# A change to a kernel

A Trainium2 kernel in raw Bass. Each change is traced through the code before it is run; then its result is given, and at the end why.

## The inputs

From the reference program:

~~~python
kernel_name = 'mk_seq_postln_d1_jaxref_r4_80ed1f'
_drawn_inputs = setup_inputs
def setup_inputs(seed: int=0):
    np.random.seed(seed)
    _w = jnp.asarray
    def _L0_attn_setup():
        import jax, jax.numpy as jnp
        import numpy as np
        N_HEADS = 16
        WINDOW = 128
        EPS = 1e-06
        NEG_INF = -1e+30
        def _l2norm(t):
            n = jnp.sqrt(jnp.sum(t * t, axis=-1, keepdims=True))
            return t / jnp.maximum(n, EPS)
        key = jax.random.key(seed)
        ks = jax.random.split(key, 5)
        B, T, D = (2, 512, 256)
        scale = 1.0 / np.sqrt(D)
        return {'x': jax.random.normal(ks[0], (B, T, D), dtype=jnp.float32), 'Wq': jax.random.normal(ks[1], (D, D), dtype=jnp.float32) * scale, 'Wk': jax.random.normal(ks[2], (D, D), dtype=jnp.float32) * scale, 'Wv': jax.random.normal(ks[3], (D, D), dtype=jnp.float32) * scale, 'Wo': jax.random.normal(ks[4], (D, D), dtype=jnp.float32) * scale}
    _L0_attn_in = _L0_attn_setup()
    def _L0_ffn_setup():
        import jax, jax.numpy as jnp
        import numpy as np
        def _binarize(w):
            alpha = jax.lax.stop_gradient(jnp.mean(jnp.abs(w), axis=1, keepdims=True))
            bw = alpha * jnp.sign(w)
            return w + jax.lax.stop_gradient(bw - w)
        key = jax.random.key(seed)
        k1, k2, k3, k4, k5 = jax.random.split(key, 5)
        D, H = (256, 1024)
        x = jax.random.normal(k1, (64, 196, D), dtype=jnp.float32)
        w1 = jax.random.normal(k2, (H, D), dtype=jnp.float32) * 0.02
        b1 = jax.random.normal(k3, (H,), dtype=jnp.float32) * 0.02
        w2 = jax.random.normal(k4, (D, H), dtype=jnp.float32) * 0.02
        b2 = jax.random.normal(k5, (D,), dtype=jnp.float32) * 0.02
        return {'x': x, 'w1': w1, 'b1': b1, 'w2': w2, 'b2': b2}
    _L0_ffn_in = _L0_ffn_setup()
    _d = {'L0_attn_x': _L0_attn_in['x'], 'L0_attn_Wq': _L0_attn_in['Wq'], 'L0_attn_Wk': _L0_attn_in['Wk'], 'L0_attn_Wv': _L0_attn_in['Wv'], 'L0_attn_Wo': _L0_attn_in['Wo'], 'L0_ffn_w1': _L0_ffn_in['w1'], 'L0_ffn_b1': _L0_ffn_in['b1'], 'L0_ffn_w2': _L0_ffn_in['w2'], 'L0_ffn_b2': _L0_ffn_in['b2']}
    _x0 = _d['L0_attn_x']
    _d['L0_attn_x'] = jax.random.normal(jax.random.fold_in(jax.random.key(seed), 1), (1, 4096, 256), dtype=_x0.dtype)
    del _x0
    return _d
def setup_inputs(seed=0):
    import zlib
    import numpy as np
    out = dict(_drawn_inputs(seed))
    spreads = {}
    factors = {'L0_ffn_b1': 8.0, 'L0_ffn_b2': 2.923}
    for name, (base, spread) in spreads.items():
        noise = np.random.default_rng([zlib.crc32(name.encode()), seed]).standard_normal(out[name].shape)
        drawn = base * np.exp(spread * noise) if base else spread * noise
        out[name] = jnp.asarray(drawn.astype(out[name].dtype))
    for name, factor in factors.items():
        out[name] = (out[name] * factor).astype(out[name].dtype)
    return out
~~~

## The kernel

This version passes the check below. Parts that the changes do not touch are left out, as marked.

~~~python
import math
from contextlib import ExitStack
import numpy as np
import concourse.bass as bass
from concourse import mybir
F32 = mybir.dt.float32
F16 = mybir.dt.float16
I32 = mybir.dt.int32
ALU = mybir.AluOpType
ACT = mybir.ActivationFunctionType
AX = mybir.AxisListType
P = 128
D = 256
DC = D // P
T = 4096
NB = T // P
H = 16
HD = D // H
XS = 4
CH = 4
NC = H // CH
HID = 1024
HC = HID // P
GB = 4
NG = NB // GB
LATE = 5
Y_SCALE = 2.0 ** 11
NORM_EPS = 1e-6
LN_EPS = 1e-5
QK_SCALE = 2.0 ** 10
FADE_ZERO = 72
SLOPES = [2.0 ** (-8.0 * h / (H - 1)) for h in range(H)]
NORM_OPS = 6
WARM = 8
WARM_AGAIN = 14
WARM_BETWEEN = 6
OWN_AT, NEAR_AT = (2, 3, 4, 5), (0, 1)
def head_of(c, hp, t):
    return CH * c + 2 * t + hp
SLOTS = [head_of(c, hp, t) for c in range(NC) for hp in range(2) for t in range(2)]
WO_SLOTS = [SLOTS[CH * (2 * half + k) + m] for k in range(DC) for m in range(CH) for half in range(2)]
def slope_parts(h):
    slope = float(np.float32(SLOPES[h]))
    unit = 2.0 ** (math.floor(math.log2(slope)) - 14)
    high = math.floor(slope / unit) * unit
    return high, slope - high
HIDDEN_BANKS = (2, 3, 4, 5, 6, 2, 3, 4, 7, 5, 6, 2, 3, 4, 7, 5)
FIRST_BANKS = (0, 2, 3, 4, 5, 6, 2, 3)
FIRST_BY_ACT = (1, 3, 5, 6, 7)
def hidden_bank(n, k, par):
    return FIRST_BANKS[k] if isinstance(n, int) and n == 0 else HIDDEN_BANKS[par * HC + k]
def high_count(n, k):
    if isinstance(n, int) and n == 0:
        return FIRST_BY_ACT.index(k) + 1
    return len(FIRST_BY_ACT) + n * HC - HC + k + 1
def bank_age(at):
    before = HIDDEN_BANKS + HIDDEN_BANKS[:at]
    return next(n for n in range(1, len(before) + 1) if before[-n] == HIDDEN_BANKS[at])
def count(sem_engine, sem, value):
    if isinstance(value, int) and value <= 0:
        return
    sem_engine.wait_ge(sem, value)
def norm_base(i, next3):
    return (i + 3) * NORM_OPS if next3 else NB * NORM_OPS + (i - NB + 3) * (NORM_OPS - 1) - 1
def norm_columns(next3, ln):
    return slice(0 if next3 else 2 * H, 2 * H + 1 if ln else 2 * H)
def build(nc, x, xT, wqkvT, woT, w1, w1T, b1c, w2T, b2, out):
    with ExitStack() as ctx:
        def sb(name, shape, dt=F32):
            return ctx.enter_context(nc.sbuf_tensor(name, shape, dt))
        def sem(name):
            return ctx.enter_context(nc.semaphore(name))
# ... lines 73 to 97 left out
        ss = sb("ss", [P, 2 * H])
        half = sb("half", [P, 2 * H + 1])
        lnx = sb("lnx", [P, 2 * H + 1])
        nt_a = sb("nt_a", [P, 2 * H + 1])
        nt_b = sb("nt_b", [P, 2 * H + 1])
        rnorm = sb("rnorm", [P, 2 * H + 1])
# ... lines 104 to 108 left out
        turned = sb("turned", [P, H, 2 * HD])
        rden = sb("rden", [P, H])
# ... lines 111 to 113 left out
        mv = sb("mv", [P, 2])
# ... lines 115 to 127 left out
        h_unscale = sb("h_unscale", [P, 1])
        z = sb("z", [P, GB, D])
        resid_group = resid[:].rearrange("p (g b) d -> p g b d", b=GB)
        zstats = sb("zstats", [P, 6])
        last_stats = sb("last_stats", [P, 2, 6])
        zmv = sb("zmv", [P, 2, GB, 2])
        zrstd = sb("zrstd", [P, 2, GB])
        shift = sb("shift", [P, 2 * GB])
        fifth_shift = sb("fifth_shift", [P, 2])
        eps = sb("eps", [P, 1])
        ps = ctx.enter_context(nc.psum_tensor("ps", [P, 8, 512], F32))
        QK, VO, SC, OT = (0, 2), 1, 3, 7
        ZBANKS, LAST_ZBANKS = (0, 1, 0, 1), (0, 1, 2, 3)
        LAST_HALVES = 3, 4
        turned_at, bound_at, mean_at = ps[0:1, SC + 3, 0:P], ps[:, SC + 3, P:P + 1], ps[:, VO, 0:D]
        x_in = [sem(f"x_in_{n}") for n in range(XS)]
        wqk_in = [sem(f"wqk_in_{k}") for k in range(DC)]
        wv_in, wo_in = sem("wv_in"), sem("wo_in")
        first_resid = [sem("first_resid_pair"), sem("second_resid_pair")]
        w2_in, w1t_in, bias_in = sem("w2_in"), sem("w1t_in"), sem("bias_in")
        w1_in = sem("w1_in")
        consts = sem("consts")
        id_zero, idx_made, layout = sem("id_zero"), sem("idx_made"), sem("layout")
        id_made = sem("id_made")
        fade_made = sem("fade_made")
        qkproj_done, sq_done, ss_done, newton, qkn_done = (
            sem(n) for n in ("qkproj_done", "sq_done", "ss_done", "newton", "qkn_done"))
        first_high, first_low = sem("first_high"), sem("first_low")
# ... lines 156 to 158 left out
        v_done, v_ready = sem("v_done"), sem("v_ready")
        s_done, exp_done, cut_ready = sem("s_done"), sem("exp_done"), sem("cut_ready")
        pv_done, sums_turned = sem("pv_done"), sem("sums_turned")
        rden_done, onorm_done = sem("rden_done"), sem("onorm_done")
        ot_ready, wo_done = sem("ot_ready"), sem("wo_done")
        resid_done, stats_done, aggr_done, ln_seed = (
            sem(n) for n in ("resid_done", "stats_done", "aggr_done", "ln_seed"))
# ... lines 166 to 185 left out
        def _(sp):
            def load_block(n, slot):
                count(sp, v_done, n - XS + 1)
                sp.dma_start(xt[:, slot], xT[n]).then_inc(x_in[slot], 16)
                sp.dma_start(resid[:, n, :], x[n]).then_inc(x_in[slot], 16)
# ... lines 191 to 235 left out
            for s in range(XS):
                cols = slice(s * HID // XS, s * HID // XS + HID // XS)
                turn_parts(NB - 3 * XS + s, s)
                load_block(NB - 2 * XS + s, s)
                sp.dma_start(w1_t[:, :, cols], w1T[:, :, cols]).then_inc(w1t_in, 16)
            for s in range(XS):
                rows = slice(s * HC // XS, s * HC // XS + HC // XS)
# ... lines 243 to 245 left out
            def turn_y(n, par):
                low, used = n * GB + GB, n * HC - HC
                if not isinstance(n, int):
                    low, used = sp.to_reg(low), sp.to_reg(used)
                sp.wait_ge(wv_in, 16)
                sp.wait_ge(ylo_done, low)
                count(sp, h_done, used if not isinstance(n, int) or n > 1 else 0)
                sp.dma_start_transpose(yT[:, par].rearrange("p a k b t -> p (a k b) t"),
                                       yparts[:, par].rearrange("p a k b t -> p (a k b t)")).then_inc(y_in[par], 16)
# ... lines 255 to 259 left out
            def store_group(g, par):
                sp.wait_ge(z_ready, g * GB + GB)
                sp.dma_start(out[g], resid_group[:, g]).then_inc(stored[par], 16)
# ... lines 263 to 281 left out
        def _(pe):
            def scores(i, c, par, slot, both):
# ... lines 284 to 290 left out
                if c == 0:
                    pe.wait_ge(qk_in[par], turned)
                    if slot == 0:
                        count(pe, again_in, again)
# ... lines 295 to 309 left out
            def weighted_sum(q, c, slot, near=True):
# ... lines 311 to 319 left out
                for n in range(2 if near else 1):
                    for m in range(CH):
                        if n == 0:
                            v, p = faded[:, 0, slot, CH * c + m, :], prob[:, OWN_AT[slot], CH * c + m, :]
                        else:
                            v, p = faded[:, 1, (slot + 1) % XS, CH * c + m, :], prob[:, NEAR_AT[(slot + 1) % 2], CH * c + m, :]
                        mm = nc.tensor.matmul(ps[32 * m:32 * m + HD + 1, OT, P * c:P * c + P], v, p,
                                              start=(n == 0), stop=(n == 1 or not near))
                if c == NC - 1:
                    mm.then_inc(pv_done, 1)
            def project_qk(n, slot):
                pe.wait_ge(x_in[slot], (n - slot) * (32 // XS) + 16)
                count(pe, qkn_done, n - 1)
                for k in range(DC):
                    mm = nc.tensor.matmul(ps[:, QK[slot % 2], :], xt[:, slot, k, :], wqkv[:, k, 0:2 * D],
                                          start=(k == 0), stop=(k == DC - 1))
                mm.then_inc(qkproj_done, 1)
            def project_v(n, slot):
                count(pe, v_ready, n)
                for k in range(DC):
                    mm = nc.tensor.matmul(ps[:, VO, 0:D], xt[:, slot, k, :], wqkv[:, k, 2 * D:3 * D],
                                          start=(k == 0), stop=(k == DC - 1))
                mm.then_inc(v_done, 1)
            def project_out(q, par):
                pe.wait_ge(ot_ready, q + 1)
                pe.wait_ge(sums_turned, q + 2)
                for k in range(DC):
                    mm = nc.tensor.matmul(ps[:, OT, D * par:D * par + D], oT[:, par, k, :], wo[:, k, :],
                                          start=(k == 0), stop=(k == DC - 1))
                mm.then_inc(wo_done, 1)
            def project_late(q):
                pe.wait_ge(ot_ready, q + 1)
                pe.wait_ge(v_ready, NB)
                count(pe, resid_done, q if q > NB - 4 else 0)
                for k in range(DC):
                    mm = nc.tensor.matmul(ps[:, VO, D:2 * D], oT[:, q % 2, k, :], wo[:, k, :],
                                          start=(k == 0), stop=(k == DC - 1))
                mm.then_inc(wo_done, 1)
            def step(i, slot, out=True, pv=True, next1=True, next3=True, both=True, early=False,
                     amid=None, before_values=None, behind=None):
                par = slot % 2
                scores(i, 0, par, slot, both)
                scores(i, 1, par, slot, both)
                if amid:
                    amid()
                if next3:
                    project_qk(i + 3, (slot + 3) % XS)
                if out:
                    project_out(i - 4, par)
                if before_values:
                    before_values()
                if next1 and not early:
                    project_v(i + 1, (slot + 1) % XS)
                scores(i, 2, par, slot, both)
                scores(i, 3, par, slot, both)
                if early:
                    project_v(i + 1, (slot + 1) % XS)
                if behind:
                    behind()
                if pv:
                    for c in range(NC):
                        weighted_sum(i - 2, c, (slot - 2) % XS)
            def keep_warm(times, bank):
                for n in range(times):
                    nc.tensor.matmul(ps[:, bank, 0:P], mean_ones[:], mean_ones[:], start=True, stop=True)
# ... lines 385 to 406 left out
            def turn_bound():
                pe.wait_ge(bound_done, 1)
                pe.wait_ge(exp_done, NB * NC)
                nc.tensor.transpose(turned_at, bound1[:], id32[:]).then_inc(bound_turned, 1)
            def spread_bound():
                pe.wait_ge(bound_max_done, 1)
                nc.tensor.matmul(bound_at, mean_ones[0:1, :], bound_max[:], start=True, stop=True).then_inc(bound_all, 1)
            def hidden(n, k, par):
# ... lines 415 to 424 left out
                elif isinstance(n, int) and n == 1:
                    used = FIRST_BANKS + HIDDEN_BANKS[HC:HC + k]
                    if bank in used:
                        pe.wait_ge(hlo_done, max(at for at, b in enumerate(used) if b == bank) + 1)
                    else:
                        pe.wait_ge(sums_turned, NB)
# ... lines 431 to 438 left out
            def first_hidden():
                pe.wait_ge(sgn_ready, 4)
                hidden(0, 0, 0)
            def means():
                pe.wait_ge(w2_summed, 3)
                pe.wait_ge(v_ready, NB)
                nc.tensor.matmul(mean_at, mean_ones[:], w2_sum[:], start=True, stop=True).then_inc(means_done, 1)
# ... lines 446 to 465 left out
            def group_step(g, par):
                for b in range(GB):
                    hidden(g + 1, 2 * b, 1 - par)
                    hidden(g + 1, 2 * b + 1, 1 - par)
                    second(g, b, par)
# ... lines 471 to 510 left out
        def _(act):
            def squares(n, par):
                act.wait_ge(qkproj_done, n + 1)
                count(act, ss_done, n)
                nc.scalar.activation(sq[:], ps[:, QK[par], :], ACT.Square, scale=1.0 / QK_SCALE).then_inc(sq_done, 1)
            def root(half_, ln_, y, done, base, seeded):
                act.wait_ge(done, base + seeded)
                nc.scalar.activation(ln_, half_, ACT.Ln, scale=-2.0).then_inc(done, 1)
                act.wait_ge(done, base + seeded + 1)
                nc.scalar.activation(y, ln_, ACT.Exp, scale=-0.5).then_inc(done, 1)
            def high_halves(n, par, first=False, again=False):
                act.wait_ge(qkn_done, n + 1)
                count(act, qk_in[par], 8 * (n - 2 - par) + 16 if not isinstance(n, int) or n >= 2 else 0)
                if again:
                    count(act, again_in, (n - 2) * (16 // XS))
                src = qkn[:, par, :].rearrange("p (h d) -> p h d", d=HD)
                made = nc.scalar.activation(parts[:, par, 0:H, 0, :], src[:, 0:H, :], ACT.Copy)
                if first:
                    made.then_inc(first_high, 1)
                nc.scalar.activation(parts[:, par, H:2 * H, 0:2, :],
                                     src[:, H:2 * H, :].unsqueeze(2).to_broadcast([P, H, 2, HD]),
                                     ACT.Copy).then_inc(hi_done, 1)
            def double(n, par):
                done = n + 1
                if not isinstance(n, int):
                    done = act.to_reg(done)
                act.wait_ge(lo_done, done)
                nc.scalar.activation(parts[:, par, 0:H, 2:4, :], parts[:, par, 0:H, 0:2, :],
                                     ACT.Copy).then_inc(parts_ready, 1)
            def step(i, slot, next2=True, next3=True, ln=True, both=True, norm=True, high_first=False,
                     squares_first=False, doubled=True, before_rows=None, amid=None, tail=None):
                par = slot % 2
                own, near = OWN_AT[slot], NEAR_AT[par]
                at = slice(near, own + 1, own - near)
                def exps(c):
                    act.wait_ge(s_done, i * NC + c + 1)
                    if c == 0:
                        count(act, pv_done, i - 2)
                    banks = ps[:, SC + 2 * (c % 2):SC + 2 * (c % 2) + 2, :]
                    if both:
                        to = prob[:, at, CH * c:CH * c + CH, :].rearrange("p s h q -> p h s q")
                        scored = banks.rearrange("p b (t s q) -> p (b t) s q", t=2, s=2)
                    else:
                        to = prob[:, own, CH * c:CH * c + CH, :]
                        scored = banks.rearrange("p b (t q) -> p (b t) q", t=2)[:, :, P:2 * P]
                    nc.scalar.activation(to, scored, ACT.Exp, scale=QK_SCALE ** -2).then_inc(exp_done, 1)
                if high_first:
                    high_halves(i + 2, par, again=slot == 0)
                exps(0)
                exps(1)
                if next2 and not high_first and not squares_first:
                    high_halves(i + 2, par, again=slot == 0)
                if next3:
                    squares(i + 3, 1 - par)
                if before_rows:
                    before_rows()
                if squares_first:
                    high_halves(i + 2, par, again=slot == 0)
                if amid:
                    amid()
                exps(2)
                exps(3)
                if norm and (next3 or ln):
                    norm_of(i, next3, ln)
                if next2 and doubled:
                    double(i + 2, par)
                if tail:
                    tail()
            def norm_of(i, next3, ln):
                base, cols = norm_base(i, next3), norm_columns(next3, ln)
                if not next3:
                    act.wait_ge(ln_seed, i - 3)
                root(half[:, cols], lnx[:, cols], rnorm[:, cols], newton, base, 1)
            def signs2(quarter):
                rows = slice(quarter * HC // GB, quarter * HC // GB + HC // GB)
                act.wait_ge(w2_in, 16)
                nc.scalar.activation(sgn2[:, rows, :], w2_t[:, rows, :], ACT.Sign).then_inc(sgn_ready, 1)
            def signs1(quarter):
                cols = slice(quarter * HID // GB, quarter * HID // GB + HID // GB)
                act.wait_ge(w1t_in, 16 * XS)
                nc.scalar.activation(sgn1[:, :, cols], w1_t[:, :, cols], ACT.Sign).then_inc(sgn_ready, 1)
            nc.scalar.preload_act_table_set("natural_log_exp_and_others")
            act.wait_ge(layout, 4)
            nc.scalar.activation(fade_parts[:], fade_parts[:], ACT.Exp, scale=-1.0).then_inc(fade_made, 1)
            squares(0, 0)
# ... lines 596 to 609 left out
            def high_y(n, b, par):
                act.wait_ge(y_done, n * GB + b + 1)
                count(act, y_in[par], (n - par) * 8)
                nc.scalar.activation(yparts[:, par, 0, :, b, :], resid4[:, n * GB + b, :, :], ACT.Copy).then_inc(yhi_done, 1)
            def gelu_of(n, k, par):
                act.wait_ge(h_done, n * HC + k + 1)
                bank = ps[:, hidden_bank(n, k, par), :]
                nc.scalar.activation(bank, bank, ACT.Gelu, bias=bias1[:, k:k + 1],
                                     scale=alpha1[:, k:k + 1]).then_inc(gelu_done, 1)
            def high_hidden(n, k, par):
                act.wait_ge(gelu_done, n * HC + k + 1)
                nc.scalar.activation(hid[par][:, 0, k, :], ps[:, hidden_bank(n, k, par), :], ACT.Copy,
                                     scale=h_scale[:]).then_inc(hhi_done, 1)
# ... lines 623 to 637 left out
            def high_pair():
                high_y(1, 2, 1)
                high_y(1, 3, 1)
            def last_signs():
                signs2(2)
                signs2(3)
# ... lines 644 to 674 left out
            def end_rows(n, rows, shifts, scales):
                act.wait_ge(end_root, n + 1)
                for b, m in enumerate(rows):
                    nc.scalar.activation(resid[:, m, :], resid[:, m, :], ACT.Identity, bias=shifts[:, b:b + 1],
                                         scale=scales[:, b:b + 1]).then_inc(rows_by_act, 1)
# ... lines 680 to 684 left out
        def _(dve):
            def rsqrt_seed(s, half_, eps, op, done, scale=1.0):
                nc.vector.tensor_scalar(half_, s, eps, -0.5 / scale ** 2, op, ALU.mult).then_inc(done, 1)
            def rsqrt_round(half_, a, b, y, done, base):
                dve.wait_ge(done, base + 3)
                nc.vector.tensor_tensor(a, half_, y, ALU.mult).then_inc(done, 1)
                dve.wait_ge(done, base + 4)
                nc.vector.tensor_tensor(b, a, y, ALU.mult).then_inc(done, 1)
                dve.wait_ge(done, base + 5)
                nc.vector.scalar_tensor_tensor(out=y, in0=b, scalar=1.5, in1=y, op0=ALU.add,
                                               op1=ALU.mult).then_inc(done, 1)
            def turn_sums(q):
                dve.wait_ge(pv_done, q + 1)
                count(dve, onorm_done, q)
                nc.vector.transpose(turned[:].rearrange("p b d -> p (b d)"), ps[:, OT, :]).then_inc(sums_turned, 1)
            def scale_sums(q, par):
                dve.wait_ge(sums_turned, q + 1)
                nc.vector.reciprocal(rden[:], turned[:, :, HD]).then_inc(rden_done, 1)
                dve.wait_ge(rden_done, q + 1)
                count(dve, ot_ready, q)
                nc.vector.tensor_tensor(otok[:].rearrange("p b a d -> p a b d"),
                                        turned[:, :, 0:HD].rearrange("p (a b) d -> p a b d", a=2),
                                        rden[:].rearrange("p (a b) -> p a b", a=2).unsqueeze(3).to_broadcast(
                                            [P, 2, H // 2, HD]),
                                        ALU.mult).then_inc(onorm_done, 1)
                dve.wait_ge(onorm_done, q + 1)
                count(dve, wo_done, q - 1)
                nc.vector.transpose(oT[:, par].rearrange("p k t -> p (k t)"),
                                    otok[:].rearrange("p b a d -> p (b a d)")).then_inc(ot_ready, 1)
            def outputs(q):
                turn_sums(q)
                scale_sums(q, q % 2)
            def add_output(q, par=0, late=False):
                if isinstance(q, int) and q == 0:
                    dve.wait_ge(first_resid[0], 16 * 2)
                dve.wait_ge(wo_done, q + 1)
                added = ps[:, VO, D:2 * D] if late else ps[:, OT, D * par:D * par + D]
                nc.vector.tensor_tensor(resid[:, q, :], resid[:, q, :], added, ALU.add).then_inc(resid_done, 1)
            def row_stats(n, to):
                dve.wait_ge(consts, 2)
                dve.wait_ge(resid_done, n + 1)
                count(dve, aggr_done, n)
                nc.vector.bn_stats(stats[:], resid[:, n, :]).then_inc(stats_done, 1)
                dve.wait_ge(consts, 2)
                dve.wait_ge(stats_done, n + 1)
                count(dve, y_done, n if to is mv else 0)
                nc.vector.bn_aggr(to[:], stats[:]).then_inc(aggr_done, 1)
            def double(n, par):
                dve.wait_ge(lo_done, n + 1)
                nc.vector.tensor_copy(parts[:, par, 0:H, 2:4, :],
                                      parts[:, par, 0:H, 0:2, :]).then_inc(parts_ready, 1)
            def split_keys(n):
                dve.wait_ge(hi_done, n + 1)
                nc.vector.tensor_tensor(parts[:, n, H:2 * H, 2:4, :],
                                        qkn[:, n, D:2 * D].rearrange("p (h d) -> p h d", d=HD).unsqueeze(2).to_broadcast(
                                            [P, H, 2, HD]),
                                        parts[:, n, H:2 * H, 0:2, :], ALU.subtract).then_inc(first_low, 1)
                double(n, n)
            def fade_values(n, slot):
                dve.wait_ge(v_done, n + 1)
                count(dve, pv_done, n - 3)
                v = ps[:, VO, 0:D].rearrange("p (h d) -> p h d", d=HD)
                nc.vector.tensor_tensor(faded[:, :, slot, :, 0:HD], v.unsqueeze(1).to_broadcast([P, 2, H, HD]),
                                        fade[:].unsqueeze(3).to_broadcast([P, 2, H, HD]), ALU.mult).then_inc(v_ready, 1)
            def sums_of(n, ln):
                base = norm_base(n - 3, True)
                dve.wait_ge(sq_done, n + 1)
                count(dve, newton, base - NORM_OPS + 1)
                nc.vector.tensor_reduce(ss[:], sq[:].rearrange("p (h d) -> p h d", d=HD), AX.X, ALU.add).then_inc(ss_done, 1)
                dve.wait_ge(ss_done, n + 1)
                count(dve, qkn_done, n)
                if ln:
                    dve.wait_ge(ln_seed, n - 6)
                rsqrt_seed(ss[:], half[:, 0:2 * H], (NORM_EPS / QK_SCALE) ** 2, ALU.max, newton)
            def round_of(i, next3, ln):
                cols = norm_columns(next3, ln)
                rsqrt_round(half[:, cols], nt_a[:, cols], nt_b[:, cols], rnorm[:, cols], newton, norm_base(i, next3))
            def normalise_rows(n, par):
                dve.wait_ge(newton, norm_base(n - 3, True) + NORM_OPS)
                count(dve, lo_done, n - 1)
                nc.vector.tensor_tensor(qkn[:, par, :].rearrange("p (h d) -> p h d", d=HD),
                                        ps[:, QK[par], :].rearrange("p (h d) -> p h d", d=HD),
                                        rnorm[:, 0:2 * H].unsqueeze(2).to_broadcast([P, 2 * H, HD]),
                                        ALU.mult).then_inc(qkn_done, 1)
            def y_row(n, next3):
                dve.wait_ge(consts, 2)
                dve.wait_ge(newton, norm_base(n + 4, next3) + NORM_OPS)
                nc.vector.tensor_scalar(resid[:, n, :], resid[:, n, :], mv[:, 0:1],
                                        rnorm[:, 2 * H:2 * H + 1], ALU.subtract, ALU.mult).then_inc(y_done, 1)
            def layer_norm(n):
                row_stats(n, mv)
                dve.wait_ge(aggr_done, n + 1)
                rsqrt_seed(mv[:, 1:2], half[:, 2 * H:2 * H + 1], LN_EPS, ALU.add, ln_seed, Y_SCALE)
            def step(i, slot, prev_ln=True, ln=True, prev3=True, next1=True, next2=True, next3=True,
                     aside=None, late=None):
                par = slot % 2
                turn_sums(i - 3)
                if prev3:
                    round_of(i - 1, True, prev_ln)
                    normalise_rows(i + 2, par)
                scale_sums(i - 3, 1 - par)
                add_output(i - 4, par)
                if aside:
                    aside()
                if next1 and not next3:
                    fade_values(i + 1, (slot + 1) % XS)
                if not prev3 and prev_ln:
                    round_of(i - 1, False, True)
                if prev_ln:
                    y_row(i - 5, prev3)
                if ln:
                    layer_norm(i - 4)
                if next3:
                    sums_of(i + 3, ln)
                    fade_values(i + 1, (slot + 1) % XS)
                if late:
                    late()
            nc.vector.memset(mean_ones[:], 1.0 / HID).then_inc(layout, 1)
            nc.vector.memset(eps[:], LN_EPS * Y_SCALE ** 2)
            for n, h in enumerate(SLOTS):
                for part, slope in enumerate(slope_parts(h)):
                    made = nc.vector.memset(slope_of[:, part, n:n + 1], slope)
            made.then_inc(layout, 1)
            nc.vector.memset(ps[:, OT, :], 0.0).then_inc(consts, 1)
            nc.vector.memset(ps[:, SC:SC + 4, :], 0.0)
            dve.wait_ge(idx_made, 1)
            nc.vector.tensor_copy(idx[:], idx_i[:]).then_inc(idx_made, 1)
            dve.wait_ge(idx_made, 2)
# ... lines 813 to 826 left out
            def abs_w2(first, last):
                cols = slice(first, last)
                dve.wait_ge(w2_in, 16)
                nc.vector.tensor_reduce(w2_sum[:, cols], w2_t[:, :, cols].rearrange("p k d -> p d k"), AX.X, ALU.add,
                                        apply_absolute_value=True).then_inc(w2_summed, 1)
            def abs_w1(first, last):
                rows = slice(first, last)
                dve.wait_ge(w1_in, 16 * XS)
                nc.vector.tensor_reduce(alpha1[:, rows], w1_nat[:, rows, :], AX.X, ALU.add,
                                        apply_absolute_value=True).then_inc(abs_done, 1)
            def take_bound():
                dve.wait_ge(bound_turned, 1)
                nc.vector.tensor_reduce(bound_max[:], turned_at, AX.X, ALU.max).then_inc(bound_max_done, 1)
            sums_of(0, False)
            round_of(-3, True, False)
            normalise_rows(0, 0)
            sums_of(1, False)
            split_keys(0)
            round_of(-2, True, False)
            normalise_rows(1, 1)
            dve.wait_ge(first_low, 1)
            sums_of(2, False)
            split_keys(1)
            round_of(-1, True, False)
            normalise_rows(2, 0)
            dve.wait_ge(first_low, 2)
            fade_values(0, 0)
            abs_w2(0, P)
            sums_of(3, False)
            double(2, 0)
            fade_values(1, 1)
            round_of(0, True, False)
            normalise_rows(3, 1)
            fade_values(2, 2)
            sums_of(4, False)
            double(3, 1)
            round_of(1, True, False)
            normalise_rows(4, 0)
            abs_w2(P, P + P // 2)
            sums_of(5, False)
            double(4, 0)
            round_of(2, True, False)
            outputs(0)
            normalise_rows(5, 1)
            fade_values(3, 3)
            sums_of(6, False)
            fade_values(4, 0)
            double(5, 1)
            step(4, 0, prev_ln=False)
            dve.wait_ge(first_resid[1], 16 * 2)
            with dve.Fori(0, (NB - 12) // XS) as t:
                for n in range(XS):
                    step(t * XS + 5 + n, (n + 1) % XS)
            def bound_rows():
                dve.wait_ge(abs_done, 2)
                nc.vector.scalar_tensor_tensor(out=bound[:], in0=bias1[:], scalar=-1.0, in1=alpha1[:], op0=ALU.mult,
                                               op1=ALU.add).then_inc(abs_done, 1)
                nc.vector.tensor_tensor(hpos[:], bias1[:], alpha1[:], ALU.add).then_inc(abs_done, 1)
                dve.wait_ge(abs_done, 4)
                nc.vector.tensor_tensor(bound[:], bound[:], hpos[:], ALU.max).then_inc(abs_done, 1)
                nc.vector.tensor_scalar(alpha1[:], alpha1[:], 1.0 / (D * Y_SCALE), None, ALU.mult).then_inc(abs_done, 1)
                dve.wait_ge(abs_done, 6)
                nc.vector.tensor_reduce(bound1[:], bound[:], AX.X, ALU.max).then_inc(bound_done, 1)
            def scale_bound():
                dve.wait_ge(bound_all, 1)
                nc.vector.tensor_scalar(bound1[:], bound_at, 1e-30 / HID, HID * 2.0 ** -14, ALU.max, ALU.mult).then_inc(abs_done, 1)
            def hidden_scales():
                dve.wait_ge(abs_done, 7)
                nc.vector.reciprocal(h_scale[:], bound1[:]).then_inc(abs_done, 1)
                dve.wait_ge(abs_done, 8)
                nc.vector.tensor_scalar(h_scale[:].bitcast(I32), h_scale[:].bitcast(I32), 0x7F800000, None,
                                        ALU.bitwise_and).then_inc(abs_done, 1)
                dve.wait_ge(abs_done, 9)
                nc.vector.tensor_scalar(h_unscale[:].bitcast(I32), h_scale[:].bitcast(I32), -1.0, float(254 << 23),
                                        ALU.mult, ALU.add).then_inc(abs_done, 1)
            def keep_means():
                dve.wait_ge(means_done, 1)
                nc.vector.tensor_copy(alpha2[:], mean_at).then_inc(prep, 1)
            def second_scale():
                dve.wait_ge(prep, 1)
                dve.wait_ge(abs_done, 10)
                nc.vector.tensor_scalar(alpha2[:], alpha2[:], h_unscale[:], Y_SCALE, ALU.mult, ALU.mult).then_inc(abs_done, 1)
            def last_quarter():
                abs_w2(P + P // 2, D)
            def first_rows():
                abs_w1(0, HC // 2)
                dve.wait_ge(bias_in, 16 * 2)
                nc.vector.tensor_scalar(bias2[:], bias2[:], Y_SCALE, None, ALU.mult).then_inc(bias_ready, 1)
            def means_and_rows():
                keep_means()
                abs_w1(HC // 2, HC)
                bound_rows()
# ... lines 919 to 924 left out
            def hidden_low(n, k, par):
                bank = ps[:, hidden_bank(n, k, par), :]
                if not isinstance(n, int) or n > 0 or k in FIRST_BY_ACT:
                    dve.wait_ge(hhi_done, high_count(n, k))
                else:
                    dve.wait_ge(gelu_done, k + 1)
                    nc.vector.tensor_scalar(hid[0][:, 0, k, :], bank, h_scale[:], None, ALU.mult).then_inc(hhi_first, 1)
                    dve.wait_ge(hhi_first, k // 2 + 1)
                nc.vector.scalar_tensor_tensor(out=hid[par][:, 1, k, :], in0=bank, scalar=h_scale[:],
                                               in1=hid[par][:, 0, k, :], op0=ALU.mult,
                                               op1=ALU.subtract).then_inc(hlo_done, 1)
            def scale_out(g, b, banks=ZBANKS):
                m = g * GB + b
                dve.wait_ge(ffn2_done, m + 1)
                if not isinstance(g, int) or g > 0:
                    dve.wait_ge(zsum, m - GB + 1)
                nc.vector.tensor_tensor(z[:, b, :], ps[:, banks[b], 0:D], alpha2[:], ALU.mult).then_inc(zscaled, 1)
            def statistics(g, b, par, stat=None):
                m = g * GB + b
                counted = m + 1 if stat is None else stat
                dve.wait_ge(consts, 2)
                if b == 0:
                    count(dve, z_ready, g * GB - GB - (2 if isinstance(g, int) and g == NG - 1 else 0))
                dve.wait_ge(zsum, m + 1)
                count(dve, zaggr, m)
                nc.vector.bn_stats(zstats[:], resid[:, m, :]).then_inc(zstat, 1)
                dve.wait_ge(consts, 2)
                dve.wait_ge(zstat, counted)
                nc.vector.bn_aggr(zmv[:, par, b, :], zstats[:]).then_inc(zaggr, 1)
            def normalise(g, b, par):
                m = g * GB + b
                rooted = g + 1
                dve.wait_ge(consts, 2)
                dve.wait_ge(zrooted, rooted)
                nc.vector.tensor_scalar(resid[:, m, :], resid[:, m, :], zmv[:, par, b, 0:1], zrstd[:, par, b:b + 1],
                                        ALU.subtract, ALU.mult).then_inc(z_ready, 1)
            def late_row(b):
                dve.wait_ge(consts, 2)
                dve.wait_ge(late_rooted, 1)
                nc.vector.tensor_scalar(resid[:, NB - LATE + b, :], resid[:, NB - LATE + b, :], mv_late[:, b, 0:1],
                                        late_rstd[:, b:b + 1], ALU.subtract, ALU.mult).then_inc(y_done, 1)
            def finish_first():
                for b in range(GB):
                    scale_out(0, b)
                    for k in (2 * b, 2 * b + 1):
                        hidden_low(1, k, 1)
                    if b > 1:
                        late_row(b - 2)
                    if b > 0:
                        statistics(0, b - 1, 0)
            def finish_group(g, par):
                for b in range(GB):
# ... lines 977 to 995 left out
                    if b > 0:
                        statistics(g, b - 1, par)
            def end_shift(n, mean, cols):
                dve.wait_ge(end_rooted, n + 1)
                nc.vector.scalar_tensor_tensor(out=shift[:, cols], in0=mean, scalar=-1.0, in1=rnorm[:, cols], op0=ALU.mult,
                                               op1=ALU.mult).then_inc(end_root, 1)
            def last_half(n):
# ... lines 1003 to 1009 left out
                nc.vector.tensor_tensor(resid[:, NB - 1, cols], z[:, GB - 1, cols], resid[:, NB - 1, cols],
                                        ALU.add).then_inc(zlast_sum, 1)
                dve.wait_ge(consts, 2)
                dve.wait_ge(zlast_sum, n + 1)
                nc.vector.bn_stats(last_stats[:, n, :], resid[:, NB - 1, cols]).then_inc(zstat, 1)
            def finish_last():
                g = NG - 1
# ... lines 1017 to 1071 left out
        def _(pool):
            nc.gpsimd.iota(idx_i[:], pattern=[[0, 1]], base=0, channel_multiplier=1).then_inc(idx_made, 1)
            nc.gpsimd.memset(power[:], -0.5)
            nc.gpsimd.memset(pad[:], LN_EPS * Y_SCALE ** 2)
# ... lines 1076 to 1081 left out
            def cut_tile(i, pair, slot, near):
                chunks = pool.to_reg(i * NC + 2 * pair + 2)
                pool.wait_ge(id_zero, 2)
                pool.wait_ge(exp_done, chunks)
                at = prob[:, NEAR_AT[slot % 2] if near else OWN_AT[slot], 2 * CH * pair:2 * CH * pair + 2 * CH, :]
                return nc.gpsimd.affine_select(out=at, in_=at, compare_op=ALU.is_ge, fill=0.0, base=-near,
                                               pattern=[[0, 2 * CH], [1 if near else -1, P]],
                                               channel_multiplier=-1 if near else 1)
            def cut_pair(i, pair, slot, both=True):
                own = cut_tile(i, pair, slot, 0)
                if both:
                    cut_tile(i, pair, slot, 1).then_inc(cut_ready, 1)
                else:
                    own.then_inc(cut_ready, 1)
            def low_halves(n, par):
                split = pool.to_reg(n + 1)
                pool.wait_ge(id_zero, 2)
                pool.wait_ge(hi_done, split)
                src = qkn[:, par, :].rearrange("p (h d) -> p h d", d=HD)
                nc.gpsimd.tensor_tensor(parts[:, par, 0:H, 1, :], src[:, 0:H, :], parts[:, par, 0:H, 0, :],
                                        ALU.subtract)
                nc.gpsimd.tensor_tensor(parts[:, par, H:2 * H, 2:4, :],
                                        src[:, H:2 * H, :].unsqueeze(2).to_broadcast([P, H, 2, HD]),
                                        parts[:, par, H:2 * H, 0:2, :], ALU.subtract).then_inc(lo_done, 1)
            def step(i, slot, next2=True, both=True, low_at=1, behind=None):
                for pair in range(NC // 2):
                    if next2 and pair == low_at:
                        low_halves(i + 2, slot % 2)
                    cut_pair(i, pair, slot, both)
                if behind:
                    behind()
# ... lines 1113 to 1123 left out
            def low_y(n, b, par):
                m = n * GB + b
                blocks = m + 1
                pool.wait_ge(id_zero, 2)
                pool.wait_ge(yhi_done, blocks)
                nc.gpsimd.tensor_tensor(yparts[:, par, 1, :, b, :], resid4[:, m, :, :], yparts[:, par, 0, :, b, :],
                                        ALU.subtract).then_inc(ylo_done, 1)
            def add_b2(n, b):
                m = n * GB + b
                blocks = m + 1
                pool.wait_ge(id_zero, 2)
                pool.wait_ge(ylo_done, blocks)
                nc.gpsimd.tensor_tensor(resid[:, m, :], resid[:, m, :], bias2[:], ALU.add).then_inc(yb_done, 1)
            def add_residual(g, b):
                m = g * GB + b
                blocks = m + 1
                pool.wait_ge(id_zero, 2)
                pool.wait_ge(yb_done, blocks)
                pool.wait_ge(zscaled, blocks)
                nc.gpsimd.tensor_tensor(resid[:, m, :], z[:, b, :], resid[:, m, :], ALU.add).then_inc(zsum, 1)
            def root(g, par):
                summed = g * GB + GB
                pool.wait_ge(id_zero, 2)
                pool.wait_ge(zaggr, summed)
                nc.gpsimd.tensor_tensor(zvar[:, 0:GB], zmv[:, par, :, 1], pad[:, 0:GB], ALU.add).then_inc(padded, 1)
                pool.wait_ge(id_zero, 2)
                pool.wait_ge(padded, g + 2)
                nc.gpsimd.tensor_tensor(zrstd[:, par, :], zvar[:, 0:GB], power[:, 0:GB], ALU.pow).then_inc(zrooted, 1)
            def late_root():
                pool.wait_ge(aggr_done, NB)
                nc.gpsimd.tensor_scalar(zvar[:], mv_late[:, :, 1], LN_EPS, Y_SCALE ** -2, ALU.add, ALU.mult).then_inc(padded, 1)
                pool.wait_ge(padded, 1)
                nc.gpsimd.tensor_tensor(late_rstd[:], zvar[:], power[:], ALU.pow).then_inc(late_rooted, 1)
            def end_root_of(n, summed, var, cols):
                blocks = cols.stop - cols.start
                pool.wait_ge(zaggr, summed)
                nc.gpsimd.tensor_tensor(zvar[:, 0:blocks], var, pad[:, 0:blocks], ALU.add).then_inc(padded, 1)
                pool.wait_ge(padded, NG + n)
                nc.gpsimd.tensor_tensor(rnorm[:, cols], zvar[:, 0:blocks], power[:, 0:blocks], ALU.pow).then_inc(end_rooted, 1)
            def group_step(g, par, nxt2=True):
                if nxt2:
# ... lines 1165 to 1202 left out
_OUT = "out_dram"
def kernel(L0_attn_x, L0_attn_Wq, L0_attn_Wk, L0_attn_Wv, L0_attn_Wo, L0_ffn_w1, L0_ffn_b1, L0_ffn_w2, L0_ffn_b2):
    import concourse.bacc as bacc
    from concourse.bass_utils import run_bass_kernel_spmd
    def cont(a):
        return np.ascontiguousarray(a)
# ... lines 1209 to 1224 left out
    args = [nc.dram_tensor(f"in_{n}", a.shape, F32, kind="ExternalInput").ap() for n, a in arrays.items()]
    out = nc.dram_tensor(_OUT, (T, D), F32, kind="ExternalOutput").ap()
# ... lines 1227 to 1230 left out
~~~

## The check

Each version is built for the chip and then run in the instruction-level simulator with its race detector on. The run must end, and the outputs must be finite and agree with the reference within bounds. A version can fail by a data race, a semaphore race, a deadlock, NaN or inf, wrong values, a read of memory that it has not written, or a refusal by the build. The simulator fills memory that was never written with NaN and refuses most reads of bytes that still belong to an earlier tile. The race detector takes semaphore waits and drains, with what follows from them, as order. Queue order serves between TensorE's matmuls and transposes, except in the row-tile case below; on another engine it does not order a compute instruction's write after an earlier compute instruction's read, whatever the distance. It also counts as data races, when nothing orders them, two engines on one PSUM bank and 32-partition quadrant, reads included; two matmuls from different row tiles of one tiling mode into one bank and quadrant; and two Pool instructions in which different Q7 cores both read or both write the same 16 partitions, the cores being counted from each operand's start partition. A wait on an engine's compute instruction covers its earlier compute instructions. Most reads of SBUF or PSUM bytes last written under another tensor's name are refused, padding included.

## Change 1, to the kernel above

~~~diff
--- before.py
+++ after.py
@@ -137,6 +137,11 @@
         eps = sb("eps", [P, 1])
         ps = ctx.enter_context(nc.psum_tensor("ps", [P, 8, 512], F32))
         QK, VO, SC, OT = (0, 2), 1, 3, 7
+        parts_in_psum = tuple(ps[:, VO, D + 64 * n:D + 64 * n + 2 * H + 1] for n in range(3))
+        def in_psum(i, next3):
+            return next3 and (not isinstance(i, int) or i >= 4)
+        def root_parts(i, next3):
+            return parts_in_psum if in_psum(i, next3) else (half[:], nt_a[:], nt_b[:])
         ZBANKS, LAST_ZBANKS = (0, 1, 0, 1), (0, 1, 2, 3)
         LAST_HALVES = 3, 4
         turned_at, bound_at, mean_at = ps[0:1, SC + 3, 0:P], ps[:, SC + 3, P:P + 1], ps[:, VO, 0:D]
@@ -336,6 +341,8 @@
                 mm.then_inc(qkproj_done, 1)
             def project_v(n, slot):
                 count(pe, v_ready, n)
+                if not isinstance(n, int) or 6 <= n < NB - 1:
+                    pe.wait_ge(newton, norm_base(n - 2, True) + NORM_OPS)
                 for k in range(DC):
                     mm = nc.tensor.matmul(ps[:, VO, 0:D], xt[:, slot, k, :], wqkv[:, k, 2 * D:3 * D],
                                           start=(k == 0), stop=(k == DC - 1))
@@ -580,7 +587,7 @@
                 base, cols = norm_base(i, next3), norm_columns(next3, ln)
                 if not next3:
                     act.wait_ge(ln_seed, i - 3)
-                root(half[:, cols], lnx[:, cols], rnorm[:, cols], newton, base, 1)
+                root(root_parts(i, next3)[0][:, cols], lnx[:, cols], rnorm[:, cols], newton, base, 1)
             def signs2(quarter):
                 rows = slice(quarter * HC // GB, quarter * HC // GB + HC // GB)
                 act.wait_ge(w2_in, 16)
@@ -746,19 +753,27 @@
                 v = ps[:, VO, 0:D].rearrange("p (h d) -> p h d", d=HD)
                 nc.vector.tensor_tensor(faded[:, :, slot, :, 0:HD], v.unsqueeze(1).to_broadcast([P, 2, H, HD]),
                                         fade[:].unsqueeze(3).to_broadcast([P, 2, H, HD]), ALU.mult).then_inc(v_ready, 1)
-            def sums_of(n, ln):
+            def sums_of(n):
                 base = norm_base(n - 3, True)
                 dve.wait_ge(sq_done, n + 1)
                 count(dve, newton, base - NORM_OPS + 1)
                 nc.vector.tensor_reduce(ss[:], sq[:].rearrange("p (h d) -> p h d", d=HD), AX.X, ALU.add).then_inc(ss_done, 1)
+            def seeds_of(n, ln):
+                to = root_parts(n - 3, True)[0]
+                if ln:
+                    dve.wait_ge(aggr_done, n - 6)
+                    rsqrt_seed(mv[:, 1:2], to[:, 2 * H:2 * H + 1], LN_EPS, ALU.add, ln_seed, Y_SCALE)
                 dve.wait_ge(ss_done, n + 1)
                 count(dve, qkn_done, n)
                 if ln:
                     dve.wait_ge(ln_seed, n - 6)
-                rsqrt_seed(ss[:], half[:, 0:2 * H], (NORM_EPS / QK_SCALE) ** 2, ALU.max, newton)
+                rsqrt_seed(ss[:], to[:, 0:2 * H], (NORM_EPS / QK_SCALE) ** 2, ALU.max, newton)
+            def seed_last(n):
+                dve.wait_ge(aggr_done, n + 1)
+                rsqrt_seed(mv[:, 1:2], half[:, 2 * H:2 * H + 1], LN_EPS, ALU.add, ln_seed, Y_SCALE)
             def round_of(i, next3, ln):
                 cols = norm_columns(next3, ln)
-                rsqrt_round(half[:, cols], nt_a[:, cols], nt_b[:, cols], rnorm[:, cols], newton, norm_base(i, next3))
+                rsqrt_round(*(part[:, cols] for part in root_parts(i, next3)), rnorm[:, cols], newton, norm_base(i, next3))
             def normalise_rows(n, par):
                 dve.wait_ge(newton, norm_base(n - 3, True) + NORM_OPS)
                 count(dve, lo_done, n - 1)
@@ -771,10 +786,6 @@
                 dve.wait_ge(newton, norm_base(n + 4, next3) + NORM_OPS)
                 nc.vector.tensor_scalar(resid[:, n, :], resid[:, n, :], mv[:, 0:1],
                                         rnorm[:, 2 * H:2 * H + 1], ALU.subtract, ALU.mult).then_inc(y_done, 1)
-            def layer_norm(n):
-                row_stats(n, mv)
-                dve.wait_ge(aggr_done, n + 1)
-                rsqrt_seed(mv[:, 1:2], half[:, 2 * H:2 * H + 1], LN_EPS, ALU.add, ln_seed, Y_SCALE)
             def step(i, slot, prev_ln=True, ln=True, prev3=True, next1=True, next2=True, next3=True,
                      aside=None, late=None):
                 par = slot % 2
@@ -793,10 +804,13 @@
                 if prev_ln:
                     y_row(i - 5, prev3)
                 if ln:
-                    layer_norm(i - 4)
+                    row_stats(i - 4, mv)
                 if next3:
-                    sums_of(i + 3, ln)
+                    sums_of(i + 3)
                     fade_values(i + 1, (slot + 1) % XS)
+                    seeds_of(i + 3, ln)
+                elif ln:
+                    seed_last(i - 4)
                 if late:
                     late()
             nc.vector.memset(mean_ones[:], 1.0 / HID).then_inc(layout, 1)
@@ -837,39 +851,46 @@
             def take_bound():
                 dve.wait_ge(bound_turned, 1)
                 nc.vector.tensor_reduce(bound_max[:], turned_at, AX.X, ALU.max).then_inc(bound_max_done, 1)
-            sums_of(0, False)
+            sums_of(0)
+            seeds_of(0, False)
             round_of(-3, True, False)
             normalise_rows(0, 0)
-            sums_of(1, False)
+            sums_of(1)
+            seeds_of(1, False)
             split_keys(0)
             round_of(-2, True, False)
             normalise_rows(1, 1)
             dve.wait_ge(first_low, 1)
-            sums_of(2, False)
+            sums_of(2)
+            seeds_of(2, False)
             split_keys(1)
             round_of(-1, True, False)
             normalise_rows(2, 0)
             dve.wait_ge(first_low, 2)
             fade_values(0, 0)
             abs_w2(0, P)
-            sums_of(3, False)
+            sums_of(3)
+            seeds_of(3, False)
             double(2, 0)
             fade_values(1, 1)
             round_of(0, True, False)
             normalise_rows(3, 1)
             fade_values(2, 2)
-            sums_of(4, False)
+            sums_of(4)
+            seeds_of(4, False)
             double(3, 1)
             round_of(1, True, False)
             normalise_rows(4, 0)
             abs_w2(P, P + P // 2)
-            sums_of(5, False)
+            sums_of(5)
+            seeds_of(5, False)
             double(4, 0)
             round_of(2, True, False)
             outputs(0)
             normalise_rows(5, 1)
             fade_values(3, 3)
-            sums_of(6, False)
+            sums_of(6)
+            seeds_of(6, False)
             fade_values(4, 0)
             double(5, 1)
             step(4, 0, prev_ln=False)
~~~

### Trace

1. Hunks, in order.
 - Setup: three 33-column views in bank VO (1), at columns 256-288, 320-352 and 384-416. `in_psum` selects them for `next3` and i >= 4 or a loop i.
 - PE `project_v`: new wait on `newton`.
 - ACT `norm_of`: its Ln reads `root_parts(i, next3)[0]`.
 - DVE: `sums_of` is split. `seeds_of` takes the layer-norm seed and the q/k seed; `seed_last` is new; `round_of` takes the views.
 - `layer_norm` goes away; `step` runs sums, fade, seeds.
 - Prologue: each `sums_of(n)` is followed by `seeds_of(n, False)`.

2. Space and shape. The views end at 417 of 512 fp32 columns, past `ps[:, VO, 0:D]`, with no overlap. No SBUF is added.

3. Operand legality. The seeds are `tensor_scalar` from `ss` or `mv` (SBUF) to fp32 PSUM. The round computes a = half*y (PSUM, SBUF), b = a*y (PSUM, SBUF), y = (b+1.5)*y (PSUM, SBUF). The Trainium skill's PSUM page lets a VectorE instruction take only one tensor input from PSUM, a second reading as zeros; each instruction here has exactly one, since `rnorm` remains in SBUF. Outputs are 4-byte. ACT reads fp32 PSUM and writes `lnx` in SBUF. Legal.

4. Who writes the views before their first read? `step(4, 0, prev_ln=False)` on DVE has ln and next3 true, so `seeds_of(7, True)` has n-3 = 4 and goes to PSUM. It writes column 32 from `mv[:, 1:2]` after `aggr_done >= 1`, then columns 0-31. ACT `norm_of(4)` reads 0-32 after newton 43, whose increment follows the DVE wait on `ln_seed >= 1`. Blocks 0 to 6 (i = -3..3) use `half`, and `round_of(3, True, False)` in step 4 is on `half` too. The loop's `round_of(i-1)` starts at i = 5, hence block index 4: both sides agree.

5. Could ACT's loop begin below 4, making `norm_of(3)` read PSUM? Its Fori is left out. However, a loop step has one `ln` flag for all trips, and block 3 has no layer-norm column while blocks from 4 have one (`prev_ln=False` in DVE step 4). A loop containing 3 with the default ln would already mismatch. So the loop most plausibly begins at 4 or later.

6. Bank conflict PE against DVE/ACT. The bank now hosts `project_v` writes, fade reads, seed writes, the Ln read and the round. For a middle trip, i = 10:
 - PE step 10 runs `project_v(11)` after `newton >= norm_base(9)+6 = 78`, the last round instruction of block index 9, issued in DVE step 10 by `round_of(9)`.
 - DVE then waits `v_done >= 12` in `fade_values(11)`, and only then runs `seeds_of(13, True)`, reaching newton 79.
 - ACT Ln waits 79 and Exp follows; `round_of(10)` in DVE step 11 waits 81, 82, 83 and ends at 84.
 - `project_v(12)` waits norm_base(10)+6 = 84.
 Every bank-1 user is therefore in a chain: PE, fade, seeds, Ln, round, PE. The moved seed is what makes this work; the layer-norm seed too was moved behind the fade.

7. First trip. `project_v(5)` has no wait in an integer step, but DVE step 4's fade waits `v_done >= 6` before the first PSUM seed. `project_v(6)` waits norm_base(4)+6 = 48, the end of `round_of(4)`. If a PE loop included n = 5, it would wait for 42, reached by `round_of(3)` in DVE step 4: harmless.

8. Last trips. The last PSUM block is i = 28, n = 31, ending at newton 192. `project_v(30)` waits norm_base(28)+6 = 192. `project_v(31)` skips the wait (`n < NB - 1`), but TensorE issue follows the sequencer's earlier wait of 192, so it is ordered. In DVE step 29, `fade_values(30)` precedes no round on the views: `round_of(28)` comes first in the step.

9. ACT against DVE in bank 1. Between the seed (base+1) and Exp (base+3), does DVE touch bank 1? After `seeds_of` come `late`, `turn_sums` (bank 7), then the round's wait at base+3. `fade_values` lies before the seed or after the round. `keep_means` and `add_output(late=True)` also read VO, but they depend on `means` and `project_late`, which wait `v_ready >= 32`; fade(31) in DVE step 30 follows round 28. Both fall after the last PSUM Ln.

10. Does `project_v` with start=True hurt the views? It clears bits of the bank, not data, and DVE/ACT reads do not use the bits. Later matmuls onto D:2D (`project_late`) begin with start=True, so they overwrite.

11. Waits that went with `layer_norm`: `aggr_done >= n+1` reappears as n-6 = i-3 in `seeds_of` and i-3 in `seed_last`. `ln_seed >= n-6` stays before the q/k seed. Old view data: the layer-norm seed writes column 32 before `count(dve, qkn_done, n)`; its previous readers (Ln, then a) are covered earlier in the step by `normalise_rows` waiting base+6. For `mv`, the next `bn_aggr` waits y_done, and `y_row` waits a newton count beyond that seed. `ss`: the rewrite waits newton base-5, the previous seed, and the read waits `ss_done`.

12. Late non-next3 steps. `seed_last(25)` in step 29 writes `half[:, 32]`; `norm_of(29, False, True)` and `round_of(29, False, True)` use `half`, `nt_a`, `nt_b`. The first reader follows `act.wait_ge(ln_seed, i - 3)` = 26, matching 26 seeds. Counts are unchanged: newton gets six per block as before.

13. Deadlock? PE step i now waits on DVE's `round_of(i-1)`. That needs pv_done from PE step i-1 (`weighted_sum(i-3)`), ACT's `norm_of(i-1)`, hence scores of i-1, and `seeds_of(i+2)`, which needs `project_v(i)` and `project_qk(i+2)`, both in PE step i-1. DVE step i before the round waits on nothing from PE step i. No cycle appears. In the prologue, `seeds_of` directly follows `sums_of`, leaving the old order.

14. Left out: the calls to `keep_warm`, whose bank is not shown, the ACT/PE loop headers and the final DVE steps. A warming matmul in bank 1 amid the loop would collide; nothing printed shows one. `layer_norm` has no remaining printed caller.

15. Weighing. No fault is found on the printed lines. The riskiest new access is ACT's Ln and the DVE round in bank 1 against the next `project_v`; `pe.wait_ge(newton, norm_base(n - 2, True) + NORM_OPS)` closes it, with the seeds put after the fade's `v_done` wait closing the other direction. The forecast is a pass; the residual risk is a bank conflict from an unseen bank-1 matmul.

Verdict before the run: it passes the check (chance of passing: 84 in 100).

### Result

The version passed the check. It also gave the right result on a Trainium2 chip.

## Why change 1 passed

A near version failed with a data race:

~~~text
PsumBankConflict: PSUM bank conflict (core 0): DVE WRITE(ps) and the earlier PE WRITE(ps) both use PSUM bank 1, partitions 0-31, and nothing orders them: the earlier instruction is PE instruction #14 and engine DVE is only synchronized with PE instructions through #10.
Prior Instruction I-432 :  PE Matmult out=[dt.float32@ps_set+512:[[4096, 128], [1, 256]]] in=[dt.float32@wqkv_set+1280:[[1536, 128], [1, 256]], dt.float32@xt_set+128:[[1024, 128], [1, 128]]] start_tensor_calc=False stop_tensor_calc=True tile_size=(128, 128) tile_position=(0, 0)  update:S[v_done]++1
[cut]
~~~

From that version to this one (the hunks that bear on the fault; 7 others are left out):

~~~diff
--- before.py
+++ after.py
@@ -138,8 +138,9 @@
         ps = ctx.enter_context(nc.psum_tensor("ps", [P, 8, 512], F32))
         QK, VO, SC, OT = (0, 2), 1, 3, 7
-        half_ps, nt_a_ps, nt_b_ps = (ps[:, VO, D + 64 * n:D + 64 * n + 2 * H + 1] for n in range(3))
-        rden_ps = ps[:, VO, D + 192:D + 192 + H]
-        def root_parts(next3):
-            return (half_ps, nt_a_ps, nt_b_ps) if next3 else (half[:], nt_a[:], nt_b[:])
+        parts_in_psum = tuple(ps[:, VO, D + 64 * n:D + 64 * n + 2 * H + 1] for n in range(3))
+        def in_psum(i, next3):
+            return next3 and (not isinstance(i, int) or i >= 4)
+        def root_parts(i, next3):
+            return parts_in_psum if in_psum(i, next3) else (half[:], nt_a[:], nt_b[:])
         ZBANKS, LAST_ZBANKS = (0, 1, 0, 1), (0, 1, 2, 3)
         LAST_HALVES = 3, 4
@@ -341,4 +342,6 @@
             def project_v(n, slot):
                 count(pe, v_ready, n)
+                if not isinstance(n, int) or 6 <= n < NB - 1:
+                    pe.wait_ge(newton, norm_base(n - 2, True) + NORM_OPS)
                 for k in range(DC):
                     mm = nc.tensor.matmul(ps[:, VO, 0:D], xt[:, slot, k, :], wqkv[:, k, 2 * D:3 * D],
@@ -752,17 +754,25 @@
                 nc.vector.tensor_tensor(faded[:, :, slot, :, 0:HD], v.unsqueeze(1).to_broadcast([P, 2, H, HD]),
                                         fade[:].unsqueeze(3).to_broadcast([P, 2, H, HD]), ALU.mult).then_inc(v_ready, 1)
-            def sums_of(n, ln):
+            def sums_of(n):
                 base = norm_base(n - 3, True)
                 dve.wait_ge(sq_done, n + 1)
                 count(dve, newton, base - NORM_OPS + 1)
                 nc.vector.tensor_reduce(ss[:], sq[:].rearrange("p (h d) -> p h d", d=HD), AX.X, ALU.add).then_inc(ss_done, 1)
+            def seeds_of(n, ln):
+                to = root_parts(n - 3, True)[0]
+                if ln:
+                    dve.wait_ge(aggr_done, n - 6)
+                    rsqrt_seed(mv[:, 1:2], to[:, 2 * H:2 * H + 1], LN_EPS, ALU.add, ln_seed, Y_SCALE)
                 dve.wait_ge(ss_done, n + 1)
                 count(dve, qkn_done, n)
                 if ln:
                     dve.wait_ge(ln_seed, n - 6)
-                rsqrt_seed(ss[:], half_ps[:, 0:2 * H], (NORM_EPS / QK_SCALE) ** 2, ALU.max, newton)
+                rsqrt_seed(ss[:], to[:, 0:2 * H], (NORM_EPS / QK_SCALE) ** 2, ALU.max, newton)
+            def seed_last(n):
+                dve.wait_ge(aggr_done, n + 1)
+                rsqrt_seed(mv[:, 1:2], half[:, 2 * H:2 * H + 1], LN_EPS, ALU.add, ln_seed, Y_SCALE)
             def round_of(i, next3, ln):
                 cols = norm_columns(next3, ln)
-                rsqrt_round(*(part[:, cols] for part in root_parts(next3)), rnorm[:, cols], newton, norm_base(i, next3))
+                rsqrt_round(*(part[:, cols] for part in root_parts(i, next3)), rnorm[:, cols], newton, norm_base(i, next3))
             def normalise_rows(n, par):
                 dve.wait_ge(newton, norm_base(n - 3, True) + NORM_OPS)
@@ -799,8 +805,11 @@
                     y_row(i - 5, prev3)
                 if ln:
-                    layer_norm(i - 4, next3)
+                    row_stats(i - 4, mv)
                 if next3:
-                    sums_of(i + 3, ln)
+                    sums_of(i + 3)
                     fade_values(i + 1, (slot + 1) % XS)
+                    seeds_of(i + 3, ln)
+                elif ln:
+                    seed_last(i - 4)
                 if late:
                     late()
~~~

The easiest place to break is bank 1. The new views share it with `project_v`, and the check's bank rule, like the Trainium skill's PSUM page, forbids two engines in one bank and quadrant with nothing ordering them, even at disjoint columns.

In the near version `sums_of` seeded `half_ps` from the first block. Its message names the `project_v` matmul that increments `v_done` (out columns 0-255 of bank 1; `xt` at offset 128, so slot 0), PE instruction #14, against a DVE write synchronized only through #10. Likely this is `project_v(0)` against a prologue seed or Newton write: those before `fade_values(0, 0)` wait on no `v_done`. The message does not name the DVE instruction.

Here `in_psum` with `i >= 4` keeps the prologue in SBUF. The first PSUM seed is `seeds_of(7, True)`, after `fade_values(5, ...)` waited `v_done` 6. In later blocks `seeds_of` runs after the fade's `dve.wait_ge(v_done, n + 1)`, and `pe.wait_ge(newton, norm_base(n - 2, True) + NORM_OPS)` holds the next `project_v` until the round is done. `project_v(12)` waits 84, the end of `round_of(10)`. Whether the prologue guard alone would have sufficed was not run.

The trace in hindsight. The forecast was right. Steps 4, 6 and 7 decided it: SBUF for blocks 0 to 6, seeds behind the fade, and `project_v` behind the round; 43, 48, 78, 79, 84 and 192 recount.

Step 12 is false in "newton gets six per block as before": tail blocks get five, as `norm_base` uses `NORM_OPS - 1` there (Ln, Exp and three round steps). The counts are indeed unchanged, so nothing follows from it. Step 3 is also inexact in "each instruction here has exactly one": the seeds read `ss` or `mv` in SBUF and take no tensor input from PSUM; only the three round instructions take one each, so the limit is still kept. In step 7, "has no wait" holds, in an integer step, only of the new `newton` wait, since `project_v(5)` still waits `v_ready` 5.

Step 5 guessed the left-out ACT loop start, and step 14 left the unseen `keep_warm` calls open. The pass shows that neither does harm in the simulator, and the chip run also gave the right result.

To carry over. When scratch operands move into a PSUM bank that TensorE also writes, check both directions for every block, the prologue included: a wait on the matmul before the first scratch write, and a wait on the last scratch use before the next matmul.
